# Transformer layer: self and cross attention, MLP and routed experts

A Trainium2 kernel in raw Bass, and a series of changes to it. Each change is traced through the code, then its result is given.

The kernel takes two batch rows, one pair, at a time. Each engine runs `body(0, False)` and then a loop that overlaps the attention of pair j with the MLP, router and nine experts (one shared, eight routed) of pair j - 1; a tail finishes the last pair. The sync engine moves data and builds matmul operands such as `q_op` and `xk_op`, the tensor engine fills the PSUM tensors `pa` and `pw`, and the scalar, vector and GPSIMD engines empty or transform what lies between. Order across engines comes from semaphores that only count up: a `Signal` adds `per` a pair, and `before`, `part` and `done` turn a pair index into a threshold.

## The inputs

The reference program's inputs, by name, type and shape:

~~~text
L0_attn_hidden_states: float32 [32, 256, 128]
L0_attn_encoder_hidden_states: float32 [1, 256, 128]
L0_attn_scorer_logits: float32 [1, 256]
L0_attn_ln1_g: float32 [128]
L0_attn_ln1_b: float32 [128]
L0_attn_c_attn_w: float32 [128, 384]
L0_attn_c_attn_b: float32 [384]
L0_attn_attn_proj_w: float32 [128, 128]
L0_attn_attn_proj_b: float32 [128]
L0_attn_lnx_g: float32 [128]
L0_attn_lnx_b: float32 [128]
L0_attn_q_attn_w: float32 [128, 128]
L0_attn_q_attn_b: float32 [128]
L0_attn_x_kv_w: float32 [128, 256]
L0_attn_x_kv_b: float32 [256]
L0_attn_x_proj_w: float32 [128, 128]
L0_attn_x_proj_b: float32 [128]
L0_attn_ln2_g: float32 [128]
L0_attn_ln2_b: float32 [128]
L0_attn_fc_w: float32 [128, 512]
L0_attn_fc_b: float32 [512]
L0_attn_mlp_proj_w: float32 [512, 128]
L0_attn_mlp_proj_b: float32 [128]
L0_ffn_gate_w: float32 [128, 8]
L0_ffn_gate_b: float32 [8]
L0_ffn_sw1: float32 [1, 128, 256]
L0_ffn_sb1: float32 [1, 256]
L0_ffn_sw2: float32 [1, 128, 128]
L0_ffn_sb2: float32 [1, 128]
L0_ffn_rw1: float32 [8, 128, 256]
L0_ffn_rb1: float32 [8, 256]
L0_ffn_rw2: float32 [8, 128, 128]
L0_ffn_rb2: float32 [8, 128]
~~~

## The kernel

This version passes the check below. Parts that the changes do not touch are left out, as marked.

~~~python
import concourse.bass as bass
from concourse import mybir
from contextlib import ExitStack
from types import SimpleNamespace
F32 = mybir.dt.float32
BF16 = mybir.dt.bfloat16
ALU = mybir.AluOpType
ACT = mybir.ActivationFunctionType
AX = mybir.AxisListType
class Signal:
    def __init__(self, sem, per):
        self.sem, self.per = sem, per
    def done(self, j):
        return self.sem, j + 1 if self.per == 1 else j * self.per + self.per
    def part(self, j, k):
        return self.sem, j * self.per + k
    def before(self, j):
        return self.sem, j if self.per == 1 else j * self.per
def sandwich_kernel(nc, out, hs, enc, scorer, ln1_g, ln1_b, c_attn_w, c_attn_b, attn_proj_w, attn_proj_b,
                    lnx_g, lnx_b, q_attn_w, q_attn_b, x_kv_w, x_kv_b, x_proj_w, x_proj_b, ln2_g, ln2_b,
                    fc_w, fc_b, mlp_proj_w, mlp_proj_b, gate_w, gate_b, sw1, sb1, sw2, sb2, rw1, rb1, rw2, rb2):
    B, T, D = hs.shape
    H, HD = 16, 8
    NE = rw1.shape[0]
    NC = fc_w.shape[1] // 128
    PAIRS = B // 2
    NT = 2 * T
    NB = NT // 128
    EPS = 1e-5
    SCALE = float(HD) ** -0.5
    MASKED = -3.0e38
    QPARTS = [0, 1, 2, 0, 1, 0]
    KPARTS = [0, 0, 0, 1, 1, 2]
    ROW_BIAS, ROWS_S, ROW_MAX, ROWS_ST = 64, 96, 96, 99
    XW = 130
    ctx = ExitStack()
    with ctx:
        ctx.enter_context(nc.allow_non_contiguous_dma(reason="small vectors and permuted rows, once"))
        def sb(name, shape, dt=F32):
            return ctx.enter_context(nc.sbuf_tensor(name, shape, dt))
        def signal(name, per):
            return Signal(ctx.enter_context(nc.semaphore(name)), per)
# ... lines 43 to 135 left out
        pa = ctx.enter_context(nc.psum_tensor("pa", [128, 4, 512], F32))
        pw = ctx.enter_context(nc.psum_tensor("pw", [128, 4, 512], F32))
# ... lines 138 to 152 left out
        def attention(n, cross):
# ... lines 154 to 171 left out
            a.mT_ps, a.mT_sb, a.m_dma = signal(n + "_mT_ps", 1), signal(n + "_mT_sb", 1), signal(n + "_m_dma", 16)
            a.st_ps, a.exp, a.pv = signal(n + "_st_ps", H), signal(n + "_exp", H), signal(n + "_pv", 8)
            a.ctx_sb, a.cT_ps = signal(n + "_ctx_sb", 2), signal(n + "_cT_ps", 2)
            a.rden, a.ctx_n = signal(n + "_rden", 2), signal(n + "_ctx_n", 2)
            a.nT_ps, a.nT_sb = signal(n + "_nT_ps", 1), signal(n + "_nT_sb", 1)
            a.o_ps, a.h = signal(n + "_o_ps", 1), signal(n + "_h", 1)
            return a
        sa = attention("self", False)
        ca = attention("cross", True)
        h1b = signal("h1b", 1)
        h2b = signal("h2b", 1)
        def norm(n):
            return SimpleNamespace(stats=signal(n + "_stats", NB), aggr=signal(n + "_aggr", NB),
                                   var_eps=signal(n + "_var_eps", 1), rstd=signal(n + "_rstd", 1),
                                   out=signal(n + "_out", NB))
# ... lines 187 to 195 left out
        a_ps, b_ps, silu = signal("a_ps", NE + 1), signal("b_ps", NE + 1), signal("silu", NE + 1)
        h_sb, e_ps = signal("h_sb", NE + 1), signal("e_ps", NE + 1)
        acc_sb = signal("acc_sb", 1 + NB * NE)
        o_ready = signal("o_ready", NB)
# ... lines 200 to 204 left out
        def rows_dh(v):
            return v.rearrange("(h d o) -> d h o", d=HD, o=1)
        def load_setup(eng, half):
            jobs = [(w[:], s) for w, s in wide]
# ... lines 209 to 223 left out
                        jobs += [(cols[p:p + 16, n:n + 1],
                                  v.rearrange("(s a j d o) -> s j a d o", s=2, a=2, j=4, o=1)[s, j])]
            jobs += [(bfc[:], fc_b.rearrange("(c p) -> p c", p=128))]
            jobs += [(w[:], v.rearrange("(o n) -> o n", o=1).to_broadcast([128, n]))
                     for w, v, n in ((bo, attn_proj_b, D), (bxo, x_proj_b, D), (bmlp, mlp_proj_b, D), (bgate, gate_b, NE))]
            jobs += [(enc_tm[:], enc[0].rearrange("(k p) f -> p k f", p=128)), (key_bias[:], scorer)]
            for o, i in jobs[half::2]:
                eng.dma_start(o, i).then_inc(loaded.sem, 16)
            return len(jobs)
        LOADS = []
        PADS = 14
        XK_PARTS = 17
        SETUP_MADE = XK_PARTS + 2
        @block.sync
        def _(sp):
            def pair_of(x, j):
                return x[bass.ds(sp.snap(2 * j), 2)].rearrange("b (q p) f -> p (b q) f", p=128)
            def load_x(j):
                src = pair_of(hs, j)
                sp.wait_ge(*y_ready.before(j))
                sp.wait_ge(*sa.x_ready.before(j))
                sp.dma_start(x_tm[:], src).then_inc(x_in.sem, 16)
            def keep_x(j):
                src = pair_of(hs, j)
                sp.wait_ge(*xn_ready.before(j))
                sp.dma_start(x_keep[:], src).then_inc(x_kept.sem, 16)
            def store_out(j):
                dst = pair_of(out, j)
                sp.wait_ge(*o_ready.done(j))
                sp.dma_start(dst, o_tm[:]).then_inc(o_dma.sem, 16)
            def operand(a, parts, op, which, hi, mid, lo, dma, j):
                sp.wait_ge(*hi.done(j))
                sp.wait_ge(*a.nT_ps.before(j))
                for made_part, n in ((hi, 0), (mid, 1), (lo, 2)):
                    if n:
                        sp.wait_ge(*made_part.done(j))
                    for slot in range(6):
                        if which[slot] == n:
                            sp.dma_start(op[slot * HD:(slot + 1) * HD, :, :], parts[:, n, :]).then_inc(dma.sem, 16)
            def max_rows(a, j):
                sp.wait_ge(*a.mT_sb.done(j))
                sp.dma_start(a.qop[ROW_MAX:ROW_MAX + 3, :, :], maxT[:]).then_inc(a.m_dma.sem, 16)
            def body(j, behind):
                operand(sa, q_parts, q_op, QPARTS, sa.qhi, sa.qmid, sa.qlo, sa.q_dma, j)
                operand(sa, k_parts, k_op, KPARTS, sa.khi, sa.kmid, sa.klo, sa.k_dma, j)
                max_rows(sa, j)
                keep_x(j)
                operand(ca, q_parts, xq_op, QPARTS, ca.qhi, ca.qmid, ca.qlo, ca.q_dma, j)
                max_rows(ca, j)
                if behind:
                    store_out(j - 1)
            load_x(0)
            n = load_setup(sp, 0)
            LOADS.append(n)
            sp.wait_ge(padded.sem, PADS)
            sp.wait_ge(made.sem, XK_PARTS)
            for slot in range(6):
                sp.dma_start(xk_op[slot * HD:(slot + 1) * HD, :, :], kx_parts[:, KPARTS[slot], :]).then_inc(xk_dma.sem, 16)
            for n in range(3):
                sp.dma_start(xk_op[ROW_BIAS + n:ROW_BIAS + n + 1, :, :],
                             bias_parts[:, n:n + 1, :].to_broadcast([1, H, T])).then_inc(xk_dma.sem, 16)
            body(0, False)
            load_x(1)
            with sp.Fori(1, PAIRS - 1) as i:
                body(i, True)
                load_x(i + 1)
            body(PAIRS - 1, True)
            store_out(PAIRS - 1)
            sp.wait_ge(*o_dma.done(PAIRS - 1))
        @block.gpsimd
        def _(pool):
            pool.memset(identf[:], 0.0).then_inc(filled.sem, 1)
            pool.memset(identb[:], 0.0).then_inc(filled.sem, 1)
            pool.memset(mask_q[:], 0.0).then_inc(filled.sem, 1)
            pool.memset(mask_k[:], 0.0).then_inc(filled.sem, 1)
            pool.memset(xmask_q[:], 0.0).then_inc(filled.sem, 1)
            pool.memset(xmask_k[:], 0.0).then_inc(filled.sem, 1)
            pool.memset(lower[:], 1.0).then_inc(filled.sem, 1)
            pool.memset(half_neg[:], -0.5).then_inc(filled.sem, 1)
            pool.memset(gates[:], 1.0).then_inc(filled.sem, 1)
            pool.wait_ge(filled.sem, 9)
            def select(m, cmp, fill, base, pattern, channel):
                pool.affine_select(out=m, in_=m, compare_op=cmp, fill=fill, base=base, pattern=pattern,
                                   channel_multiplier=channel).then_inc(shaped.sem, 1)
            select(identf[:], ALU.not_equal, 1.0, 0, [[-1, 128]], 1)
# ... lines 309 to 316 left out
            def power(n_var, n_out, var, out_, j):
                pool.wait_ge(*n_var)
                pool.tensor_tensor(out_, var, half_neg[:], ALU.pow).then_inc(n_out.sem, 1)
            def low_part(r, parts, a_r, a_mid, a_lo, a_dma, j):
                pool.wait_ge(*a_r.done(j))
                pool.wait_ge(*a_mid.done(j))
                pool.wait_ge(*a_dma.before(j))
                pool.tensor_tensor(parts[:, 2, :], r[:], parts[:, 1, :], ALU.subtract).then_inc(a_lo.sem, 1)
            def add_bias(dst, base, bias, ready, before, out_sig, j):
                pool.wait_ge(*ready)
                if before is not None:
                    pool.wait_ge(*before)
                pool.tensor_tensor(dst[:], base[:], bias[:].rearrange("p (o f) -> p o f", o=1).to_broadcast([128, NB, D]),
                                   ALU.add).then_inc(out_sig.sem, 1)
            def norm_power(n, tile, row, j):
                power(n.var_eps.done(j), n.rstd, tile[:, row, :], tile[:, row + 1, :], j)
            def front(j):
                power(var_y.part(j, 1), rstd_y, tiny[:, 0, :], tiny[:, 1, :], j)
                power(var_y.done(j), rstd_01, tiny[:, 3, :], tiny[:, 4, :], j)
                add_bias(y_tm, y_tm, bo, y_ready.done(j), None, yb_ready, j)
                low_part(qr, q_parts, sa.qr, sa.qmid, sa.qlo, ca.q_dma, j)
                low_part(kr, k_parts, sa.kr, sa.kmid, sa.klo, sa.k_dma, j)
            def mlp(j):
                norm_power(n_mlp, tiny_y, 0, j)
                norm_power(n_post, tiny_y, 0, j)
                norm_power(n_z, tiny_y, 0, j)
            def middle(j):
                norm_power(ca, tiny, 5, j)
                add_bias(h1, h1, bxo, ca.x_ready.done(j), None, h1b, j)
                low_part(qr, q_parts, ca.qr, ca.qmid, ca.qlo, sa.q_dma, j)
            def body(j, behind):
                front(j)
                if behind:
                    mlp(j - 1)
                middle(j)
                if behind:
                    norm_power(n_end, tiny_y, 0, j - 1)
            body(0, False)
            with pool.Fori(1, PAIRS) as i:
                body(i, True)
            mlp(PAIRS - 1)
            norm_power(n_end, tiny_y, 0, PAIRS - 1)
        @block.scalar
        def _(act):
            n = load_setup(act, 1)
            total = 16 * n
            act.wait_ge(loaded.sem, total)
            act.wait_ge(enc_ps.sem, 1)
            act.activation(encT[:], pw[:, 0, 0:T], ACT.Identity).then_inc(enc_sb.sem, 1)
            act.wait_ge(enc_ps.sem, 2)
            act.activation(kxf[:], pw[:, 1, 0:T], ACT.Identity, bias=cols[:, BXK:BXK + 1]).then_inc(enc_sb.sem, 1)
            act.activation(kx_parts[:, 0, :], pw[:, 1, 0:T], ACT.Identity, bias=cols[:, BXK:BXK + 1]).then_inc(enc_sb.sem, 1)
            def features(a, g, b, j, dst, before):
                act.wait_ge(*a.xT_ps.done(j))
                for w in before:
                    act.wait_ge(*w)
                act.activation(dst[:], pw[:, 0, :], ACT.Identity, bias=cols[:, b:b + 1],
                               scale=cols[:, g:g + 1]).then_inc(a.xT_sb.sem, 1)
# ... lines 375 to 394 left out
            def max_rows(a, j, other):
                act.wait_ge(*a.mT_ps.done(j))
                act.wait_ge(*other)
                act.activation(maxT[:], pw[0:3 * H, 0, :].bitcast(BF16)[:, 0:NT], ACT.Identity).then_inc(a.mT_sb.sem, 1)
            def exps(a, j):
                for g in range(H):
                    four, pair = divmod(g, 2)
                    act.wait_ge(*a.st_ps.part(j, g + 1))
                    if four >= 2:
                        act.wait_ge(*a.pv.part(j, four - 1))
                    else:
                        act.wait_ge(*(ca.pv.before(j) if a is sa else sa.pv.done(j)))
                    act.activation(probs[:, four % 2, 2 * pair:2 * pair + 2, 0:T + a.seen],
                                   pa[:, 2 * (g % 2):2 * (g % 2) + 2, 0:T + a.seen], ACT.Exp).then_inc(a.exp.sem, 1)
            def context_copy(a, s, j):
                act.wait_ge(*a.pv.part(j, 4 * s + 4))
                act.wait_ge(*(ca.cT_ps.before(j) if a is sa else sa.cT_ps.done(j)))
                act.activation(ctx_fm[:, s, :], pw[:, 2 + s, :], ACT.Identity).then_inc(a.ctx_sb.sem, 1)
            def context_T(a, bv, j):
                act.wait_ge(*a.nT_ps.done(j))
                act.wait_ge(*(ca.o_ps.before(j) if a is sa else sa.o_ps.done(j)))
                act.activation(ctxT[:], pw[:, 2, :], ACT.Identity, bias=cols[:, bv:bv + 1]).then_inc(a.nT_sb.sem, 1)
            def middle(j):
                features(ca, GX, BX, j, xT, [sa.v_ps.done(j)])
                high_part(1, qf, q_parts, cols[:, BXQS:BXQS + 1], SCALE, ca.q_ps.done(j),
                          [sa.qr.done(j), sa.q_dma.done(j)], ca.qf, ca.qhi)
            def mlp(j):
                act.wait_ge(*x3T_ps.done(j))
                act.wait_ge(*fc_ps.before(j))
                act.activation(x3T[:], pa[:, 0, :], ACT.Identity, bias=cols[:, B2:B2 + 1],
                               scale=cols[:, G2:G2 + 1]).then_inc(x3T_sb.sem, 1)
                act.wait_ge(*mlp_ps.before(j))
                for c in range(NC):
                    act.wait_ge(*fc_ps.part(j, c + 1))
                    act.activation(geluT[:, c, :], pa[:, (c + 1) % 4, :], ACT.Gelu_apprx_tanh,
                                   bias=bfc[:, c:c + 1]).then_inc(gelu.sem, 1)
            def router(j):
                act.wait_ge(*zT_ps.done(j))
                act.wait_ge(*b_ps.before(j))
                act.activation(zT[:], pa[:, 2, :], ACT.Identity).then_inc(zT_sb.sem, 1)
                act.wait_ge(*route.part(j, 3))
                act.activation(prob[:], logit[:], ACT.Exp).then_inc(gate_exp.sem, 1)
            def gates_T(j):
                act.wait_ge(*gatesT_ps.done(j))
                act.wait_ge(*e_ps.part(j, 0))
                act.activation(gatesT[:], pa[0:NE + 1, 3, :], ACT.Identity).then_inc(gatesT_sb.sem, 1)
            def experts(j, first, last):
                for n in range(first, last):
                    e = n - 1 if n else NE
                    act.wait_ge(*a_ps.part(j, n + 1))
                    act.wait_ge(*h_sb.part(j, n))
                    act.activation(silu_a[:], pa[:, 0, :], ACT.Silu, bias=b1[:, e, 0:1]).then_inc(silu.sem, 1)
            def body(j, behind):
                front(j)
                values(j)
                if behind:
                    mlp(j - 1)
                    router(j - 1)
                    gates_T(j - 1)
                    experts(j - 1, 0, 1)
                max_rows(sa, j, ca.m_dma.before(j))
                if behind:
                    experts(j - 1, 1, 3)
                exps(sa, j)
                context_copy(sa, 0, j)
                context_copy(sa, 1, j)
                if behind:
                    experts(j - 1, 3, 4)
                context_T(sa, BV, j)
                if behind:
                    experts(j - 1, 4, 6)
                middle(j)
                if behind:
                    experts(j - 1, 6, 8)
                max_rows(ca, j, sa.m_dma.done(j))
                if behind:
                    experts(j - 1, 8, 9)
                exps(ca, j)
                context_copy(ca, 0, j)
                context_copy(ca, 1, j)
                context_T(ca, BXV, j)
            act.wait_ge(made.sem, SETUP_MADE)
            body(0, False)
            with act.Fori(1, PAIRS) as i:
                body(i, True)
            mlp(PAIRS - 1)
            router(PAIRS - 1)
            gates_T(PAIRS - 1)
            experts(PAIRS - 1, 0, 1)
            experts(PAIRS - 1, 1, NE + 1)
        @block.vector
        def _(dve):
            for op in (q_op, xq_op, k_op, xk_op):
                dve.memset(op[32:64].bitcast(mybir.dt.uint32), 0).then_inc(padded.sem, 1)
                dve.memset(op[64:128].bitcast(mybir.dt.uint32), 0).then_inc(padded.sem, 1)
            dve.wait_ge(padded.sem, 8)
            dve.memset(xq_op[ROW_BIAS:ROW_BIAS + 3], 1.0).then_inc(padded.sem, 1)
            dve.memset(k_op[ROW_MAX:ROW_MAX + 3], -1.0).then_inc(padded.sem, 1)
            dve.memset(xk_op[ROW_MAX:ROW_MAX + 3], -1.0).then_inc(padded.sem, 1)
            for tile in (v_st, xv_st, max_parts):
                dve.memset(tile[:], 0.0).then_inc(padded.sem, 1)
            dve.wait_ge(padded.sem, PADS)
            steps = [0]
            def make(ins):
                steps[0] += 1
                ins.then_inc(made.sem, 1)
                dve.wait_ge(made.sem, steps[0])
# ... lines 502 to 533 left out
            def normalised(dst, src, mv, r, sig, j):
                for t in range(NB):
                    dve.tensor_scalar(dst[:, t, :], src[:, t, :], mv[:, t, 0:1], r[:, t:t + 1],
                                      ALU.subtract, ALU.mult).then_inc(sig.sem, 1)
# ... lines 538 to 544 left out
            def front(j):
# ... lines 546 to 554 left out
                dve.wait_ge(*ca.h.before(j))
                normalised(y_tm, x_tm, mvx, tiny[:, 1, :], y_ready, j)
                dve.wait_ge(*rstd_01.done(j))
                dve.tensor_tensor(tiny[:, 5, :], tiny[:, 1, :], tiny[:, 4, :], ALU.mult).then_inc(sa.rstd.sem, 1)
# ... lines 559 to 582 left out
            def normalise_context(a, j):
                for n in range(2):
                    blocks = pw[:, n, :].rearrange("p (g c) -> p g c", c=16)
                    dve.wait_ge(*a.cT_ps.part(j, n + 1))
                    r = rden[:, 2 * n:2 * n + 2, :].rearrange("p t h -> p (t h)")
                    dve.reciprocal(r, blocks[:, :, HD]).then_inc(a.rden.sem, 1)
                    dve.wait_ge(*a.rden.part(j, n + 1))
                    dve.tensor_tensor(ctx_tm[:, 2 * n:2 * n + 2, :].rearrange("p t (g d) -> p (t g) d", d=HD),
                                      blocks[:, :, 0:HD],
                                      r.rearrange("p (g o) -> p g o", o=1).to_broadcast([128, 32, HD]),
                                      ALU.mult).then_inc(a.ctx_n.sem, 1)
            def add_residual(a, dst, base, ready, before, j):
                dve.wait_ge(*a.o_ps.done(j))
                dve.wait_ge(*ready)
                for w in before:
                    dve.wait_ge(*w)
                dve.tensor_tensor(dst[:].rearrange("p t f -> p (t f)"), pw[:, 3, :],
                                  base[:].rearrange("p t f -> p (t f)"), ALU.add).then_inc(a.h.sem, 1)
# ... lines 601 to 608 left out
            def middle(j):
                residual_parts(qf, qr, q_parts, ca.qf, ca.qhi, ca.qr, ca.qmid, sa.qlo.done(j), j)
            def norm_stats(n, src, ready, j):
                dve.wait_ge(*ready)
                statistics(src, sty, mvy, n.stats, n.aggr, j)
                dve.tensor_scalar(tiny_y[:, 0, :], mvy[:, :, 1], EPS, None, ALU.add).then_inc(n.var_eps.sem, 1)
                dve.wait_ge(*n.rstd.done(j))
            def mlp(j):
                norm_stats(n_mlp, h2, ca.h.done(j), j)
                normalised(x3_tm, h2, mvy, tiny_y[:, 1, :], n_mlp.out, j)
                dve.wait_ge(*n_mlp.out.done(j))
                dve.tensor_tensor(h2[:], h2[:], bmlp[:].rearrange("p (o f) -> p o f", o=1).to_broadcast([128, NB, D]),
                                  ALU.add).then_inc(h2b.sem, 1)
                dve.wait_ge(*h2b.done(j))
                dve.wait_ge(*mlp_ps.done(j))
                dve.tensor_tensor(h3[:].rearrange("p t f -> p (t f)"), pa[:, 1, :],
                                  h2[:].rearrange("p t f -> p (t f)"), ALU.add).then_inc(h3_sb.sem, 1)
                norm_stats(n_post, h3, h3_sb.done(j), j)
                normalised(h3, h3, mvy, tiny_y[:, 1, :], n_post.out, j)
                dve.wait_ge(*n_post.out.done(j))
                dve.wait_ge(*x_kept.done(j))
                dve.tensor_tensor(xn[:], h3[:], x_keep[:], ALU.add).then_inc(xn_ready.sem, 1)
                norm_stats(n_z, xn, xn_ready.done(j), j)
                normalised(z_tm, xn, mvy, tiny_y[:, 1, :], n_z.out, j)
            def router(j):
                def over_e(x):
                    return x.rearrange("p (t o) -> p t o", o=1).to_broadcast([128, NB, NE])
                dve.wait_ge(*gate_ps.done(j))
                dve.tensor_tensor(logit[:], pa[:, 3, 0:NB * NE].rearrange("p (t e) -> p t e", e=NE),
                                  bgate[:].rearrange("p (o e) -> p o e", o=1).to_broadcast([128, NB, NE]),
                                  ALU.add).then_inc(route.sem, 1)
                dve.wait_ge(*route.part(j, 1))
                dve.tensor_reduce(rt[:, 0, :], logit[:], AX.X, ALU.max).then_inc(route.sem, 1)
                dve.wait_ge(*route.part(j, 2))
                dve.tensor_tensor(logit[:], logit[:], over_e(rt[:, 0, :]), ALU.subtract).then_inc(route.sem, 1)
                dve.wait_ge(*gate_exp.done(j))
                dve.tensor_reduce(rt[:, 1, :], prob[:], AX.X, ALU.add).then_inc(route.sem, 1)
                dve.wait_ge(*route.part(j, 4))
                dve.reciprocal(rt[:, 2, :], rt[:, 1, :]).then_inc(route.sem, 1)
                dve.wait_ge(*route.part(j, 5))
                dve.tensor_tensor(logit[:], prob[:], over_e(rt[:, 2, :]), ALU.mult).then_inc(route.sem, 1)
                dve.wait_ge(*route.part(j, 6))
                for t in range(NB):
                    other = logit[:, t, :].rearrange("p (o e) -> p o e", o=1).to_broadcast([128, NE, NE])
                    own = logit[:, t, :].rearrange("p (e o) -> p e o", o=1).to_broadcast([128, NE, NE])
                    pairs = more[:, t, :].rearrange("p (e f) -> p e f", f=NE)
                    ties = same[:, t, :].rearrange("p (e f) -> p e f", f=NE)
                    dve.tensor_tensor(pairs, other, own, ALU.is_gt).then_inc(n_rank.sem, 1)
                    dve.tensor_tensor(ties, other, own, ALU.is_equal).then_inc(n_rank.sem, 1)
                dve.wait_ge(*n_rank.part(j, 2 * NB))
                dve.tensor_tensor(same[:], same[:], lower[:].rearrange("p (o e) f -> p o (e f)", o=1)
                                  .to_broadcast([128, NB, NE * NE]), ALU.mult).then_inc(n_rank.sem, 1)
                dve.wait_ge(*n_rank.part(j, 2 * NB + 1))
                dve.tensor_tensor(more[:], more[:], same[:], ALU.add).then_inc(n_rank.sem, 1)
                dve.wait_ge(*n_rank.part(j, 2 * NB + 2))
                dve.tensor_reduce(rank[:], more[:].rearrange("p t (e f) -> p (t e) f", f=NE), AX.X,
                                  ALU.add).then_inc(n_rank.sem, 1)
                dve.wait_ge(*n_rank.done(j))
                dve.scalar_tensor_tensor(out=gates[:, :, 0:NE], in0=rank[:], scalar=1.5, in1=logit[:],
                                         op0=ALU.is_lt, op1=ALU.mult).then_inc(route.sem, 3)
            def experts(j, first, last):
                for n in range(first, last):
                    e = n - 1 if n else NE
                    dve.wait_ge(*silu.part(j, n + 1))
                    dve.wait_ge(*b_ps.part(j, n + 1))
                    if n >= 2:
                        dve.wait_ge(*e_ps.part(j, n - 1))
                    dve.scalar_tensor_tensor(out=hT[:, n % 2, :], in0=pa[:, 1, :], scalar=b1[:, e, 1:2],
                                             in1=silu_a[:], op0=ALU.add, op1=ALU.mult).then_inc(h_sb.sem, 1)
                    if n > first:
                        gather(j, n - 1)
                gather(j, last - 1)
            def gather(j, n):
                dve.wait_ge(*e_ps.part(j, n + 1))
                if n == 0:
                    dve.tensor_copy(acc[:].rearrange("p t f -> p (t f)"), pa[:, 2, :]).then_inc(acc_sb.sem, 1)
                else:
                    for t in range(NB):
                        dve.wait_ge(*acc_sb.part(j, 1 if n == 1 else 1 + NB * (n - 2) + t + 1))
                        dve.scalar_tensor_tensor(out=acc[:, t, :], in0=pa[:, 2 + n % 2, t * D:(t + 1) * D],
                                                 scalar=gates[:, t, n - 1:n], in1=acc[:, t, :],
                                                 op0=ALU.mult, op1=ALU.add).then_inc(acc_sb.sem, 1)
            def finish(j):
                norm_stats(n_end, acc, acc_sb.done(j), j)
                normalised(acc, acc, mvy, tiny_y[:, 1, :], n_end.out, j)
                dve.wait_ge(*n_end.out.done(j))
                dve.wait_ge(*o_dma.before(j))
                for t in range(NB):
                    dve.tensor_tensor(o_tm[:, t, :], acc[:, t, :], xn[:, t, :], ALU.add).then_inc(o_ready.sem, 1)
            def body(j, behind):
                front(j)
                if behind:
                    mlp(j - 1)
                maxima(sa, j)
                if behind:
                    router(j - 1)
                    experts(j - 1, 0, 1)
                    experts(j - 1, 1, 3)
                normalise_context(sa, j)
                if behind:
                    experts(j - 1, 3, 4)
                after_self(j)
                if behind:
                    experts(j - 1, 4, 6)
                middle(j)
                maxima(ca, j)
                if behind:
                    experts(j - 1, 6, 8)
                    experts(j - 1, 8, 9)
                    finish(j - 1)
                normalise_context(ca, j)
                add_residual(ca, h2, h1, h1b.done(j), [], j)
            body(0, False)
            with dve.Fori(1, PAIRS) as i:
                body(i, True)
            mlp(PAIRS - 1)
            router(PAIRS - 1)
            experts(PAIRS - 1, 0, 1)
            experts(PAIRS - 1, 1, NE + 1)
            finish(PAIRS - 1)
        @block.tensor
        def _(pe):
            pe.wait_ge(shaped.sem, 9)
            pe.wait_ge(loaded.sem, 16 * LOADS[0])
            for k in range(2):
                last = pe.transpose(pw[:, 0, k * 128:(k + 1) * 128], enc_tm[:, k, :], identf[:])
            last.then_inc(enc_ps.sem, 1)
            pe.wait_ge(made.sem, 8)
            pe.wait_ge(enc_sb.sem, 1)
            pe.matmul(pw[:, 1, 0:T], wxk[:], encT[:], start=True, stop=True).then_inc(enc_ps.sem, 1)
            for k in range(2):
                last = pe.matmul(pw[:, 2, k * D:(k + 1) * D], encT[:, k * 128:(k + 1) * 128], wxkv[:, D:2 * D],
                                 start=True, stop=True)
            last.then_inc(enc_ps.sem, 1)
            pe.wait_ge(made.sem, SETUP_MADE)
            pe.wait_ge(xk_dma.sem, 16 * 9)
            def transposes(bank, src, sig):
                for t in range(NB):
                    last = pe.transpose(bank[:, t * 128:(t + 1) * 128], src[:, t, :], identf[:])
                last.then_inc(sig.sem, 1)
            def front(j):
                pe.wait_ge(*sa.x_ready.done(j))
                pe.wait_ge(*ca.ctx_n.before(j))
                transposes(pw[:, 0, :], x1_tm, sa.xT_ps)
                pe.wait_ge(*sa.xT_sb.done(j))
                pe.matmul(pw[:, 1, :], wq[:], xT[:], start=True, stop=True).then_inc(sa.q_ps.sem, 1)
                pe.wait_ge(*ca.nT_sb.before(j))
                pe.matmul(pw[:, 2, :], wk[:], xT[:], start=True, stop=True).then_inc(sa.k_ps.sem, 1)
                pe.wait_ge(*ca.h.before(j))
                for t in range(NB):
                    last = pe.matmul(pw[:, 3, t * D:(t + 1) * D], xT[:, t * 128:(t + 1) * 128], wqkv[:, 2 * D:3 * D],
                                     start=True, stop=True)
                last.then_inc(sa.v_ps.sem, 1)
            def scores(a, j):
# ... lines 763 to 765 left out
                for g in range(H):
# ... lines 767 to 769 left out
                    for h in (2 * hh, 2 * hh + 1):
                        bank = pa[:, 2 * (g % 2) + h % 2, :]
                        q0 = b * T
                        k0 = 0 if a.cross else b * T
                        pe.matmul(bank[:, 0:T], a.qop[0:ROWS_S, h, q0 + 128:q0 + 256], a.kop[0:ROWS_S, h, k0:k0 + T],
                                  start=True, stop=False, skip_group_check=True)
                        pe.matmul(bank[:, T:T + a.seen], a.qop[0:ROWS_S, h, q0:q0 + 128],
                                  a.kop[0:ROWS_S, h, k0:k0 + a.seen], start=False, stop=False, skip_group_check=True)
                        mask = a.mq[:] if a.cross else a.mq[:].rearrange("p a b -> p (a b)")
                        last = pe.matmul(bank[:, 128:T + a.seen], identb[:], mask, start=False, stop=True,
                                         skip_group_check=True)
                    last.then_inc(a.s_ps.sem, 1)
            def max_rows(a, j):
                pe.wait_ge(*a.m3.done(j))
                pe.wait_ge(*(sa.xT_sb.done(j) if a is sa else ca.xT_sb.done(j)))
                for t in range(NB):
                    last = pe.transpose(pw[:, 0, :].bitcast(BF16)[:, t * 128:(t + 1) * 128],
                                        max_parts[:, t].rearrange("p a h -> p (a h)"), identb[:])
                last.then_inc(a.mT_ps.sem, 1)
            def score_group(a, g, j):
# ... lines 790 to 792 left out
                q0 = b * T
                k0 = 0 if a.cross else b * T
                late = T - a.seen
                for n in range(2):
# ... lines 797 to 802 left out
                    if a.cross:
                        pe.matmul(bank[:, 0:128], identb[:], a.mk[:, 0:128], start=False, stop=False, skip_group_check=True)
                        last = pe.matmul(bank[:, T:T + XW], identb[:], a.mk[:, 128:128 + XW], start=False, stop=True,
                                         skip_group_check=True)
                    else:
                        pe.matmul(bank[:, 0:128], identb[:], a.mk[:, 0, :], start=False, stop=False, skip_group_check=True)
                        last = pe.matmul(bank[:, T:T + 128], identb[:], a.mk[:, 1, :], start=False, stop=True,
                                         skip_group_check=True)
                last.then_inc(a.st_ps.sem, 1)
            def value_group(a, four, j):
                s, b, aa = four // 4, four // 2 % 2, four % 2
# ... lines 814 to 826 left out
            def attend(a, j):
                pe.wait_ge(*a.m_dma.done(j))
                if not a.cross:
                    pe.wait_ge(*a.v_sb.done(j))
                    pe.wait_ge(*a.khi.done(j))
                else:
                    pe.wait_ge(*sa.nT_sb.done(j))
                    pe.wait_ge(*sa.h.done(j))
# ... lines 835 to 841 left out
            def context_T(a, j):
                pe.wait_ge(*a.mT_sb.done(j))
                pe.wait_ge(*a.qhi.done(j))
                pe.wait_ge(*a.ctx_sb.done(j))
                for n in range(2):
                    for t in (2 * n, 2 * n + 1):
                        for s in range(2):
                            at = (t % 2) * 256 + s * 128
                            last = pe.transpose(pw[:, n, at:at + 128], ctx_fm[:, s, t * 128:(t + 1) * 128], identf[:])
                    last.then_inc(a.cT_ps.sem, 1)
            def context_back(a, j):
                pe.wait_ge(*a.ctx_n.done(j))
                transposes(pw[:, 2, :], ctx_tm, a.nT_ps)
            def project(a, w, j):
                pe.wait_ge(*a.nT_sb.done(j))
                for t in range(NB):
                    last = pe.matmul(pw[:, 3, t * D:(t + 1) * D], ctxT[:, t * 128:(t + 1) * 128], w[:],
                                     start=True, stop=True)
                last.then_inc(a.o_ps.sem, 1)
            def cross_query(j):
                pe.wait_ge(*ca.x_ready.done(j))
                transposes(pw[:, 0, :], x1_tm, ca.xT_ps)
                pe.wait_ge(*ca.xT_sb.done(j))
                pe.matmul(pw[:, 1, :], wxq[:], xT[:], start=True, stop=True).then_inc(ca.q_ps.sem, 1)
            def mlp(j):
                pe.wait_ge(*n_mlp.out.done(j))
                pe.wait_ge(*ca.exp.done(j))
                transposes(pa[:, 0, :], x3_tm, x3T_ps)
                pe.wait_ge(*x3T_sb.done(j))
                for c in range(NC):
                    pe.matmul(pa[:, (c + 1) % 4, :], wfc[:, c * 128:(c + 1) * 128], x3T[:], start=True,
                              stop=True).then_inc(fc_ps.sem, 1)
                pe.wait_ge(*gelu.done(j))
                for t in range(NB):
                    for c in range(NC):
                        last = pe.matmul(pa[:, 1, t * D:(t + 1) * D], geluT[:, c, t * 128:(t + 1) * 128], wmlp[:, c, :],
                                         start=(c == 0), stop=(c == NC - 1))
                last.then_inc(mlp_ps.sem, 1)
            def router(j):
                pe.wait_ge(*n_z.out.done(j))
                transposes(pa[:, 2, :], z_tm, zT_ps)
                pe.wait_ge(*zT_sb.done(j))
                for t in range(NB):
                    last = pe.matmul(pa[:, 3, t * NE:(t + 1) * NE], zT[:, t * 128:(t + 1) * 128], wgate[:],
                                     start=True, stop=True)
                last.then_inc(gate_ps.sem, 1)
            def up(j, n):
                e = n - 1 if n else NE
                if n:
                    pe.wait_ge(*silu.part(j, n))
                pe.matmul(pa[:, 0, :], w1[:, e, 0:128], zT[:], start=True, stop=True).then_inc(a_ps.sem, 1)
                if n:
                    pe.wait_ge(*h_sb.part(j, n))
                pe.matmul(pa[:, 1, :], w1[:, e, 128:256], zT[:], start=True, stop=True).then_inc(b_ps.sem, 1)
            def down(j, n):
                e = n - 1 if n else NE
                if n >= 2:
                    pe.wait_ge(*acc_sb.part(j, 1 + NB * (n - 2)))
                if n == 0:
                    pe.wait_ge(*route.done(j))
                    for t in range(NB):
                        last = pe.transpose(pa[0:NE + 1, 3, t * 128:(t + 1) * 128], gates[:, t, :], identf[:])
                    last.then_inc(gatesT_ps.sem, 1)
                    pe.wait_ge(*gatesT_sb.done(j))
                pe.wait_ge(*h_sb.part(j, n + 1))
                for t in range(NB):
                    to = pa[:, 2 + n % 2, t * D:(t + 1) * D]
                    last = pe.matmul(to, hT[:, n % 2, t * 128:(t + 1) * 128], w2[:, e, :], start=True, stop=(n > 0))
                    if n == 0:
                        last = pe.matmul(to, gatesT[:, t * 128:(t + 1) * 128], b2[:], start=False, stop=True)
                last.then_inc(e_ps.sem, 1)
            def experts(j, first, last):
                up(j, first)
                for n in range(first + 1, last):
                    up(j, n)
                    down(j, n - 1)
                down(j, last - 1)
            def shared_banks_free(j, n):
                pe.wait_ge(*acc_sb.part(j, 1 + NB * (n - 1)))
            def body(j, behind):
                front(j)
                if behind:
                    mlp(j - 1)
                    pe.wait_ge(*h3_sb.done(j - 1))
                else:
                    pass
                scores(sa, j)
                if behind:
                    pe.wait_ge(*sa.s_max.done(j))
                    router(j - 1)
                    experts(j - 1, 0, 1)
                max_rows(sa, j)
                if behind:
                    experts(j - 1, 1, 3)
                    shared_banks_free(j - 1, 3)
                attend(sa, j)
                context_T(sa, j)
                if behind:
                    pe.wait_ge(*sa.exp.done(j))
                    experts(j - 1, 3, 4)
                context_back(sa, j)
                project(sa, wo, j)
                if behind:
                    experts(j - 1, 4, 6)
                cross_query(j)
                if behind:
                    shared_banks_free(j - 1, 6)
                else:
                    pe.wait_ge(*sa.exp.done(j))
                scores(ca, j)
                if behind:
                    pe.wait_ge(*ca.s_max.done(j))
                    experts(j - 1, 6, 8)
                max_rows(ca, j)
                if behind:
                    experts(j - 1, 8, 9)
                    shared_banks_free(j - 1, 9)
                attend(ca, j)
                context_T(ca, j)
                context_back(ca, j)
                project(ca, wxo, j)
            body(0, False)
            with pe.Fori(1, PAIRS) as i:
                body(i, True)
            mlp(PAIRS - 1)
            pe.wait_ge(*h3_sb.done(PAIRS - 1))
            router(PAIRS - 1)
            experts(PAIRS - 1, 0, 1)
            experts(PAIRS - 1, 1, NE + 1)
_INS = ['hidden_states', 'encoder_hidden_states', 'scorer_logits', 'ln1_g', 'ln1_b', 'c_attn_w', 'c_attn_b',
        'attn_proj_w', 'attn_proj_b', 'lnx_g', 'lnx_b', 'q_attn_w', 'q_attn_b', 'x_kv_w', 'x_kv_b', 'x_proj_w',
        'x_proj_b', 'ln2_g', 'ln2_b', 'fc_w', 'fc_b', 'mlp_proj_w', 'mlp_proj_b']
_FFN = ['gate_w', 'gate_b', 'sw1', 'sb1', 'sw2', 'sb2', 'rw1', 'rb1', 'rw2', 'rb2']
def kernel(**inputs):
    import numpy as _np
    import concourse.bacc as _bacc
    from concourse import mybir as _mybir
    from concourse.bass_utils import run_bass_kernel_spmd as _run
    nc = _bacc.Bacc("TRN2", target_bir_lowering=False, num_devices=1)
    names = ["L0_attn_" + n for n in _INS] + ["L0_ffn_" + n for n in _FFN]
    arrays, args = {}, []
    for name in names:
        a = _np.ascontiguousarray(inputs[name])
        arrays[f"in_{name}"] = a
        args.append(nc.dram_tensor(f"in_{name}", a.shape, _mybir.dt.from_np(a.dtype), kind="ExternalInput").ap())
    shape = arrays["in_L0_attn_hidden_states"].shape
    out = nc.dram_tensor("out_0", shape, F32, kind="ExternalOutput").ap()
    sandwich_kernel(nc, out, *args)
    r = _run(nc, [arrays], core_ids=[0])
    return r.results[0]["out_0"]
~~~

## The check

Each version is built for the chip and then run in the instruction-level simulator with its race detector on. The run must end, and the outputs must be finite and agree with the reference within bounds. A version can fail by a data race (a PSUM bank conflict among them), a semaphore race, a deadlock, NaN or inf, wrong values, a read of memory that it has not written, or a refusal by the build. The simulator fills memory that was never written with NaN and refuses most reads of bytes that still belong to an earlier tile.

## Change 1, to the kernel above

This one passes the check and is taken as given; a later change starts from it.

~~~diff
--- before.py
+++ after.py
@@ -15,7 +15,7 @@
     def part(self, j, k):
         return self.sem, j * self.per + k
     def before(self, j):
-        return self.sem, j if self.per == 1 else j * self.per
+        return self.sem, j * self.per
 def sandwich_kernel(nc, out, hs, enc, scorer, ln1_g, ln1_b, c_attn_w, c_attn_b, attn_proj_w, attn_proj_b,
                     lnx_g, lnx_b, q_attn_w, q_attn_b, x_kv_w, x_kv_b, x_proj_w, x_proj_b, ln2_g, ln2_b,
                     fc_w, fc_b, mlp_proj_w, mlp_proj_b, gate_w, gate_b, sw1, sb1, sw2, sb2, rw1, rb1, rw2, rb2):
@@ -236,6 +236,8 @@
         SETUP_MADE = XK_PARTS + 2
         @block.sync
         def _(sp):
+            def value(n):
+                return n if isinstance(n, int) else sp.snap(n)
             def pair_of(x, j):
                 return x[bass.ds(sp.snap(2 * j), 2)].rearrange("b (q p) f -> p (b q) f", p=128)
             def load_x(j):
~~~

## Change 2, on top of change 1

~~~diff
--- before.py
+++ after.py
@@ -11,7 +11,7 @@
     def __init__(self, sem, per):
         self.sem, self.per = sem, per
     def done(self, j):
-        return self.sem, j + 1 if self.per == 1 else j * self.per + self.per
+        return self.sem, j * self.per + self.per
     def part(self, j, k):
         return self.sem, j * self.per + k
     def before(self, j):
@@ -242,8 +242,9 @@
                 return x[bass.ds(sp.snap(2 * j), 2)].rearrange("b (q p) f -> p (b q) f", p=128)
             def load_x(j):
                 src = pair_of(hs, j)
-                sp.wait_ge(*y_ready.before(j))
-                sp.wait_ge(*sa.x_ready.before(j))
+                y_made, x1_made = value(y_ready.before(j)[1]), value(sa.x_ready.before(j)[1])
+                sp.wait_ge(y_ready.sem, y_made)
+                sp.wait_ge(sa.x_ready.sem, x1_made)
                 sp.dma_start(x_tm[:], src).then_inc(x_in.sem, 16)
             def keep_x(j):
                 src = pair_of(hs, j)
@@ -254,8 +255,9 @@
                 sp.wait_ge(*o_ready.done(j))
                 sp.dma_start(dst, o_tm[:]).then_inc(o_dma.sem, 16)
             def operand(a, parts, op, which, hi, mid, lo, dma, j):
-                sp.wait_ge(*hi.done(j))
-                sp.wait_ge(*a.nT_ps.before(j))
+                scored, high_made = value(a.st_ps.before(j)[1]), value(hi.done(j)[1])
+                sp.wait_ge(a.st_ps.sem, scored)
+                sp.wait_ge(hi.sem, high_made)
                 for made_part, n in ((hi, 0), (mid, 1), (lo, 2)):
                     if n:
                         sp.wait_ge(*made_part.done(j))
@@ -482,8 +484,7 @@
             mlp(PAIRS - 1)
             router(PAIRS - 1)
             gates_T(PAIRS - 1)
-            experts(PAIRS - 1, 0, 1)
-            experts(PAIRS - 1, 1, NE + 1)
+            experts(PAIRS - 1, 0, NE + 1)
         @block.vector
         def _(dve):
             for op in (q_op, xq_op, k_op, xk_op):
@@ -725,8 +726,7 @@
                 body(i, True)
             mlp(PAIRS - 1)
             router(PAIRS - 1)
-            experts(PAIRS - 1, 0, 1)
-            experts(PAIRS - 1, 1, NE + 1)
+            experts(PAIRS - 1, 0, NE + 1)
             finish(PAIRS - 1)
         @block.tensor
         def _(pe):
@@ -743,7 +743,6 @@
                                  start=True, stop=True)
             last.then_inc(enc_ps.sem, 1)
             pe.wait_ge(made.sem, SETUP_MADE)
-            pe.wait_ge(xk_dma.sem, 16 * 9)
             def transposes(bank, src, sig):
                 for t in range(NB):
                     last = pe.transpose(bank[:, t * 128:(t + 1) * 128], src[:, t, :], identf[:])
@@ -897,6 +896,7 @@
                 pe.matmul(pa[:, 1, :], w1[:, e, 128:256], zT[:], start=True, stop=True).then_inc(b_ps.sem, 1)
             def down(j, n):
                 e = n - 1 if n else NE
+                pe.wait_ge(*h_sb.part(j, n + 1))
                 if n >= 2:
                     pe.wait_ge(*acc_sb.part(j, 1 + NB * (n - 2)))
                 if n == 0:
@@ -905,7 +905,6 @@
                         last = pe.transpose(pa[0:NE + 1, 3, t * 128:(t + 1) * 128], gates[:, t, :], identf[:])
                     last.then_inc(gatesT_ps.sem, 1)
                     pe.wait_ge(*gatesT_sb.done(j))
-                pe.wait_ge(*h_sb.part(j, n + 1))
                 for t in range(NB):
                     to = pa[:, 2 + n % 2, t * D:(t + 1) * D]
                     last = pe.matmul(to, hT[:, n % 2, t * 128:(t + 1) * 128], w2[:, e, :], start=True, stop=(n > 0))
@@ -968,8 +967,7 @@
             mlp(PAIRS - 1)
             pe.wait_ge(*h3_sb.done(PAIRS - 1))
             router(PAIRS - 1)
-            experts(PAIRS - 1, 0, 1)
-            experts(PAIRS - 1, 1, NE + 1)
+            experts(PAIRS - 1, 0, NE + 1)
 _INS = ['hidden_states', 'encoder_hidden_states', 'scorer_logits', 'ln1_g', 'ln1_b', 'c_attn_w', 'c_attn_b',
         'attn_proj_w', 'attn_proj_b', 'lnx_g', 'lnx_b', 'q_attn_w', 'q_attn_b', 'x_kv_w', 'x_kv_b', 'x_proj_w',
         'x_proj_b', 'ln2_g', 'ln2_b', 'fc_w', 'fc_b', 'mlp_proj_w', 'mlp_proj_b']
~~~

The change rewrites thresholds, swaps `operand`'s `nT_ps` wait for `st_ps`, drops the `xk_dma` wait, moves `down`'s `h_sb` wait first and merges the tail `experts` calls. Two things are to be checked: whether reads of `xk_op` stay ordered after its nine DMAs, and whether the `silu` and `h_sb` counts awaited before `down(j, 0)` signals `gatesT_ps` can be reached without that signal.

Nine copies on the SP queue fill `xk_op`, six from `kx_parts` and three from `bias_parts`, and bring `xk_dma` to 9 * 16 = 144, the count in the deleted `pe.wait_ge(xk_dma.sem, 16 * 9)`. The wait above it, `SETUP_MADE`, counts vector steps, not DMAs. `scores(ca, 0)` reads `a.kop[0:ROWS_S, h, k0:k0 + T]`, 96 rows that include the bias rows from 64. The later `xq_op` copies cannot stand in: the Trainium skill's DMA page says completion is not FIFO per issuing engine, and a copy into `HD` = 8 partitions uses at most 8 engines, while a bias row of 16 heads spreads over 16. The matmul can read a bias row still in flight.

In `down(0, 0)` the tensor engine now waits for `h_sb` 1 before signalling `gatesT_ps`. The vector engine needs `silu` 1 for that, and the scalar engine's `gates_T` needs `gatesT_ps` 1 before any Silu. That circle is a second fault, but it starts in the body for j = 1; the unordered read is met in `body(0, False)`.

Verdict: it fails with a data race.

Result: the version failed with a data race.

~~~text
RaceCondition: Single-core race (core 0)
READ(xk_op) without proper synchronization with prior op WRITE(xk_op) that updates xk_dma to 112, but this READ only waited on xk_dma >= 0. The prior op is SDMA packets on HWDGE queue of SP (qSPDynamicHW) engines 0,1,2,3,4,5,6,7,8,9,10,11,12,13,14,15 (#39 on engine 0).
Prior Instruction I-95 :  SP DMACopy out=[dt.bfloat16@xk_op_set+262144:[[4096, 1], [256, 16], [1, 256]]] in=[dt.bfloat16@bias_parts_set:[[768, 1], [0, 16], [1, 256]]] queue=qSPDynamicHW mode=Copy oob_is_err=True cce_op=AluOpType.bypass single_packet=False ant_dge_precooked=False  update:S[xk_dma]+=16
[cut]
~~~

## Change 3, to the kernel above

~~~diff
--- before.py
+++ after.py
@@ -436,7 +436,6 @@
                 act.activation(prob[:], logit[:], ACT.Exp).then_inc(gate_exp.sem, 1)
             def gates_T(j):
                 act.wait_ge(*gatesT_ps.done(j))
-                act.wait_ge(*e_ps.part(j, 0))
                 act.activation(gatesT[:], pa[0:NE + 1, 3, :], ACT.Identity).then_inc(gatesT_sb.sem, 1)
             def experts(j, first, last):
                 for n in range(first, last):
~~~

The change removes the scalar engine's wait on `e_ps.part(j, 0)` before `gates_T` writes `gatesT`. Two things are to be checked: whether `gatesT_ps.done(j)` alone orders that write after the previous pair's matmuls in `down` that read `gatesT`, and whether every later scalar write that leaned on the removed `e_ps` wait is ordered by another wait.

`gatesT` is read by `pe.matmul(to, gatesT[:, t * 128:(t + 1) * 128], b2[:], start=False, stop=True)` in `down(j - 1, 0)`. The next write waits for `gatesT_ps.done(j)`, count j + 1, which the last transpose of `down(j, 0)` raises on the same tensor engine. The Trainium skill's TensorE page states that matmuls start and complete in program order, and a transpose is one. Semaphores say the same: `gather(j - 1, 0)` waits for `e_ps.part(j - 1, 1)`, the vector engine's `router(j)` follows it, and the transposes wait for `route.done(j)`. The old reads are over when the count arrives.

The printed scalar writes that follow have guards of their own. `silu_a` waits for `h_sb.part(j, n)`, raised by the vector instruction that read the last value. `maxT` waits for `m_dma`, `probs` for `pv`, `ctx_fm` for `cT_ps` and `ctxT` for `o_ps`; in `middle`, `xT` waits for `sa.v_ps` and `q_parts` for `sa.q_dma`. In the next `mlp`, `x3T` waits for `fc_ps.before(j)` and `geluT` for `mlp_ps.before(j)`. Each names its own readers, so none depended on `e_ps`.

Verdict: it passes the check.

Result: the version passed the check.

## Change 4, to the kernel above

This one passes the check and is taken as given; a later change starts from it.

~~~diff
--- before.py
+++ after.py
@@ -475,7 +475,8 @@
                 context_T(ca, BXV, j)
             act.wait_ge(made.sem, SETUP_MADE)
             body(0, False)
-            with act.Fori(1, PAIRS) as i:
+            body(1, True)
+            with act.Fori(2, PAIRS) as i:
                 body(i, True)
             mlp(PAIRS - 1)
             router(PAIRS - 1)
@@ -719,7 +720,8 @@
                 normalise_context(ca, j)
                 add_residual(ca, h2, h1, h1b.done(j), [], j)
             body(0, False)
-            with dve.Fori(1, PAIRS) as i:
+            body(1, True)
+            with dve.Fori(2, PAIRS) as i:
                 body(i, True)
             mlp(PAIRS - 1)
             router(PAIRS - 1)
~~~

## Change 5, on top of change 4

~~~diff
--- before.py
+++ after.py
@@ -352,7 +352,8 @@
                 if behind:
                     norm_power(n_end, tiny_y, 0, j - 1)
             body(0, False)
-            with pool.Fori(1, PAIRS) as i:
+            body(1, True)
+            with pool.Fori(2, PAIRS) as i:
                 body(i, True)
             mlp(PAIRS - 1)
             norm_power(n_end, tiny_y, 0, PAIRS - 1)
@@ -436,7 +437,6 @@
                 act.activation(prob[:], logit[:], ACT.Exp).then_inc(gate_exp.sem, 1)
             def gates_T(j):
                 act.wait_ge(*gatesT_ps.done(j))
-                act.wait_ge(*e_ps.part(j, 0))
                 act.activation(gatesT[:], pa[0:NE + 1, 3, :], ACT.Identity).then_inc(gatesT_sb.sem, 1)
             def experts(j, first, last):
                 for n in range(first, last):
@@ -720,8 +720,7 @@
                 normalise_context(ca, j)
                 add_residual(ca, h2, h1, h1b.done(j), [], j)
             body(0, False)
-            body(1, True)
-            with dve.Fori(2, PAIRS) as i:
+            with dve.Fori(1, PAIRS) as i:
                 body(i, True)
             mlp(PAIRS - 1)
             router(PAIRS - 1)
@@ -963,7 +962,8 @@
                 context_back(ca, j)
                 project(ca, wxo, j)
             body(0, False)
-            with pe.Fori(1, PAIRS) as i:
+            body(1, True)
+            with pe.Fori(2, PAIRS) as i:
                 body(i, True)
             mlp(PAIRS - 1)
             pe.wait_ge(*h3_sb.done(PAIRS - 1))
~~~

The change writes out `body(1, True)` on the GPSIMD and tensor engines, puts the vector loop back to `Fori(1, PAIRS)`, and removes the `e_ps.part(j, 0)` wait from `gates_T`. Two things are to be checked: whether all engines still run each pair once with matching semaphore counts, and whether `gatesT_ps.done(j)` orders the write of `gatesT` after the previous pair's reads.

Scalar, GPSIMD and tensor engines now run `body(0, False)`, `body(1, True)` and the trips 2 to PAIRS - 1; the vector engine runs `body(0, False)` and 1 to PAIRS - 1. All four cover each pair once, and the tails are unchanged. In `body(1, True)` GPSIMD calls `mlp(0)` and raises `n_mlp.rstd` to 1, the value for which the vector engine's `n.rstd.done(j)` waits with j = 0 in its first trip. The tensor engine raises `e_ps` nine times for pair 0 there, matching the vector engine's `e_ps.part(0, n + 1)` for n = 0 to 8. Thresholds depend on the index alone.

The previous pair reads `gatesT` only in `down(j - 1, 0)`, whose last matmul raises `e_ps` to `part(j - 1, 1)`. The vector engine waits for that in `gather(j - 1, 0)`, later runs `router(j)`, and completes `route`. The tensor engine waits for `route.done(j)` before the transposes that raise `gatesT_ps`. The scalar engine's wait on `gatesT_ps.done(j)` therefore stands behind the old reads without the `e_ps` line.

Verdict: it passes the check.

Result: the version passed the check.

## Change 6, to the kernel above

~~~diff
--- before.py
+++ after.py
@@ -903,7 +903,6 @@
                         last = pe.transpose(pa[0:NE + 1, 3, t * 128:(t + 1) * 128], gates[:, t, :], identf[:])
                     last.then_inc(gatesT_ps.sem, 1)
                     pe.wait_ge(*gatesT_sb.done(j))
-                pe.wait_ge(*h_sb.part(j, n + 1))
                 for t in range(NB):
                     to = pa[:, 2 + n % 2, t * D:(t + 1) * D]
                     last = pe.matmul(to, hT[:, n % 2, t * 128:(t + 1) * 128], w2[:, e, :], start=True, stop=(n > 0))
~~~

The change removes the tensor engine's wait on `h_sb.part(j, n + 1)` in `down`, ahead of the matmuls that read `hT`. Two things are to be checked: whether the `h_sb` wait in `up(j, n)` covers the read of `hT` by `down(j, n - 1)` inside the loop of `experts`, and whether a remaining wait covers it for the closing `down(j, last - 1)`.

In the loop of `experts`, `up(j, n)` waits for `h_sb.part(j, n)`, 9j + n, before its second matmul. The vector engine's write of `hT` for expert n - 1 is increment n of that pair, so `down(j, n - 1)`, which follows, finds its half of `hT` written. The loop body is covered.

The closing call is `down(j, last - 1)`, which needs `h_sb` at 9j + last; the last `up` waited for 9j + last - 1, one short. In `experts(j - 1, 0, 1)` for pair 0 the loop is empty, and `up(0, 0)` with n = 0 waits for nothing. `down(0, 0)` then passes `route.done(0)` and `gatesT_sb.done(0)` and issues the matmul on `hT[:, 0, :]`. The scalar engine runs the Silu for n = 0 behind the copy in `gates_T` that raised `gatesT_sb`, since its queue is FIFO, and the vector engine writes `hT[:, 0, :]` only after `silu` reaches 1. The tensor engine reads as soon as the copy ends, while the Silu has not finished and the vector instruction is still to come. This is the first use of `hT`, so it reads memory that was never written.

Verdict: it reads memory that it has not written, or goes out of bounds.

Result: the version read memory that it had not written, or went out of bounds.

~~~text
RuntimeError: Attempt to read data for sbuf tensor hT (id: 92) accessed memory that's uninitialized
~~~
